# A change to a kernel

A Trainium2 kernel in raw Bass. Each change is traced through the code before it is run; then its result is given, and at the end why.

## The inputs

From the reference program:

~~~python
kernel_name = 'mk_xattn_ffn_d2_seqx_r8_9327f2'
~~~

The reference program's inputs, by name, type and shape:

~~~text
x: float32 [128, 64, 128]
ctx_1024: float32 [128, 64, 128]
L0_xattn_Wq: float32 [128, 128]
L0_xattn_bq: float32 [128]
L0_xattn_Wo: float32 [128, 128]
L0_xattn_bo: float32 [128]
L0_ffn_centroids: float32 [64, 128]
L0_ffn_expert_biases: float32 [64]
L0_ffn_Ws_up: float32 [128, 64]
L0_ffn_Ws_down: float32 [64, 128]
L0_ffn_W_up: float32 [64, 128, 64]
L0_ffn_W_down: float32 [64, 64, 128]
L1_xattn_Wq: float32 [128, 128]
L1_xattn_bq: float32 [128]
L1_xattn_Wk: float32 [128, 128]
L1_xattn_bk: float32 [128]
L1_xattn_Wv: float32 [128, 128]
L1_xattn_bv: float32 [128]
L1_xattn_Wo: float32 [128, 128]
L1_xattn_bo: float32 [128]
L1_ffn_weight: float32 [128, 128]
L1_ffn_ln_gamma: float32 [128]
L1_ffn_ln_beta: float32 [128]
~~~

## The kernel

This version passes the check below. Parts that the changes do not touch are left out, as marked.

~~~python
from contextlib import ExitStack
import numpy as np
import concourse.bass as bass
from concourse import mybir
F32 = mybir.dt.float32
F32R = mybir.dt.float32r
BF16 = mybir.dt.bfloat16
F16 = mybir.dt.float16
I32 = mybir.dt.int32
ALU = mybir.AluOpType
ACT = mybir.ActivationFunctionType
AX = mybir.AxisListType
P = 128
S = 64
D = 128
TILES = 64
H = 16
HD = D // H
E = 64
# ... lines 20 to 27 left out
def at_least(eng, sem, value):
    if isinstance(value, int) and value <= 0:
        return
    eng.wait_ge(sem, value)
# ... lines 32 to 35 left out
def pipeline(eng, count, lag, unroll, step, looped=None):
# ... lines 37 to 39 left out
    looped = count if looped is None else looped
# ... lines 41 to 53 left out
def attention(nc, cst, dram, x, ctxT, x_res, raw, held, norms, routing, shared, sem, n_tiles=TILES):
    peeled = 16
    looped = n_tiles - 16
    pieces = looped // 4 - peeled // 4
    piece = PAIRS * P // pieces
    with ExitStack() as mem:
# ... lines 60 to 64 left out
        mv = sb("a_mv", [P, 2, 2])
        ve = sb("a_ve", [P, 2, 1])
        rstd = sb("a_rstd", [P, 2, 1])
        xn = sb("a_xn", [P, 2, D])
# ... lines 69 to 91 left out
        pj = psum("pj", [P, 4, P])
        pt_in = pj[:, 3, :]
        pj_aff = pj[:, 0:2, :].rearrange("p a (b e) -> p (a b) e", e=E)
        ps = shared[:, :, 0:4 * S].rearrange("p g (h k) -> p g h k", k=S)
# ... lines 96 to 106 left out
        normed = sem("a_normed")
        biased = sem("a_biased")
        turned = sem("a_turned")
# ... lines 110 to 112 left out
        v_out = sem("a_v_out")
# ... lines 114 to 146 left out
        raw_read = sem("a_raw_read")
# ... lines 148 to 162 left out
        with nc.Block() as block:
# ... lines 164 to 206 left out
            def _(dve):
# ... lines 208 to 211 left out
                def aggregate(t, r):
                    wait_apart(dve, stats, 2 * t + 1, idle["dve"])
                    nc.vector.bn_aggr(mv[:, r % 2, :], st[:, r % 2, :]).then_inc(stats, 1)
                def norm(t, r):
                    at_least(dve, rstd_done, 2 * t + 2)
                    at_least(dve, turned, t - 1)
                    nc.vector.tensor_scalar(xn[:, r % 2, :], x_res[:, bass.ds(t, 1), :], mv[:, r % 2, 0:1],
                                            rstd[:, r % 2, :], ALU.subtract, ALU.mult).then_inc(normed, 1)
                def row_max(t, r):
                    at_least(dve, scored, t + 1)
                    nc.vector.tensor_reduce(by_group(mx[:, r % 2, :]), ps, AX.X, ALU.max).then_inc(maxed, 1)
# ... lines 223 to 231 left out
                def scale_out(t, r):
                    at_least(dve, recip, t + 1)
                    at_least(dve, o_turned, t - 1)
                    nc.vector.tensor_tensor(o[:, r % 2], po[:, :, 0:8], rden[:, r % 2, :].unsqueeze(2).to_broadcast([P, H, HD]),
                                            ALU.mult).then_inc(scaled, 1)
# ... lines 237 to 241 left out
                def route(t, r):
                    if not isinstance(t, int):
                        return
                    if t in late:
                        late[t]()
                    if t == 10:
                        at_least(dve, added, 4)
                        norms.take_stats(x_res, 0)
                    if t == 11:
                        norms.aggregate(dve, 0, idle["dve"])
                    if t == looped + 5:
                        routing.top_of(dve, 0)
                    if t == looped + 6:
                        routing.mark(dve, 0, (0, 1))
                    if t == looped + 7:
                        routing.mark(dve, 0, (2, 3))
                    if t == looped + 8:
                        routing.compare(dve, 0)
                    if looped + 9 <= t < looped + 13:
                        routing.invert(dve, 0, t - (looped + 9))
                    if t == looped + 15:
                        routing.add_up(dve, 0)
                        routing.add_eps(dve, 0)
                        routing.normalise(dve, 0)
                order = ((invert_sum, 6), (scale_out, 6), (shift, 4), (norm, 1), (add_out, 6), (stats_of, 0),
                         (aggregate, 0), (route, 0), (row_max, 3))
                turn = in_order(order, n_tiles)
# ... lines 269 to 276 left out
                def weight_mean():
                    dve.wait_ge(w_summed, 1)
                    nc.vector.tensor_scalar(cst["beta"][:], p_beta, 1.0 / (D * D), None, ALU.mult).then_inc(w_chain, 1)
# ... lines 280 to 284 left out
                def weight_round():
                    dve.wait_ge(w_chain, 4)
                    nc.vector.tensor_scalar(cst["wt"][:], wt_raw, wabs[:], 1.5 * 2 ** 23, ALU.mult, ALU.add).then_inc(w_chain, 1)
# ... lines 288 to 294 left out
                def step(t, r):
# ... lines 296 to 309 left out
                    if isinstance(t, int) and t == n_tiles + 1:
                        at_least(dve, norms.normed, 1)
                        norms.take_stats(x_res, 1)
                    if isinstance(t, int) and t == n_tiles + 2:
                        norms.aggregate(dve, 1, idle["dve"])
                nc.vector.memset(cst["ones"][:], 1.0)
# ... lines 316 to 321 left out
                pipeline(dve, n_tiles, peeled, 4, step, looped)
            @block.gpsimd
            def _(pool):
# ... lines 325 to 330 left out
                def expand(t, k):
                    at_least(pool, qk_out, t + 1)
                    at_least(pool, scored, t - 1)
                    nc.gpsimd.tensor_tensor(kx[:, k], qkT[:, k, 1].unsqueeze(2).to_broadcast([P, 2, 4, S]),
                                            cst["hmask"][:].unsqueeze(1).unsqueeze(3).to_broadcast([P, 2, 4, S]),
                                            ALU.mult).then_inc(keys, 1)
                def low_part(t, k):
                    cols = bass.ds((t // 4 - peeled // 4) * piece + (k % 2) * (piece // 2), piece // 2)
                    wait_apart(pool, high, t + k + 1, idle["pool"])
                    nc.gpsimd.tensor_tensor(cst[("wul", "wdl")[k // 2]][:, cols], raw[:, k // 2, cols],
                                            cst[("wuh", "wdh")[k // 2]][:, cols].bitcast(F32), ALU.subtract).then_inc(raw_read, 1)
                def step(t, r):
# ... lines 343 to 348 left out
                    if live(t, 3, n_tiles):
# ... lines 350 to 360 left out
                    if isinstance(t, int) and t == looped + 4:
                        routing.ends(pool, nc.gpsimd, "pool", 0)
                    if isinstance(t, int) and t == looped + 5:
                        routing.fourth_powers(pool, nc.gpsimd, "pool", 0, (0,))
                    if isinstance(t, int) and t == looped + 6:
                        routing.fourth_powers(pool, nc.gpsimd, "pool", 0, (1,))
                    if isinstance(t, int) and t == looped + 7:
                        routing.denominator(pool, nc.gpsimd, "pool", 0)
                    if isinstance(t, int) and t == looped + 8:
                        routing.low_part(pool, 0, 0)
                    if isinstance(t, int) and t == looped + 13:
                        routing.weigh_all(pool, nc.gpsimd, "pool", 0)
                    if isinstance(t, int) and t == looped + 14:
                        routing.weigh_top(pool, nc.gpsimd, "pool", 0)
                    if live(t, 0, n_tiles):
                        at_least(pool, stats, 2 * t + 2)
                        wait_apart(pool, normed, t - 1, idle["pool"])
                        nc.gpsimd.tensor_scalar(ve[:, r % 2, :], mv[:, r % 2, 1:2], 1e-5, None, ALU.add).then_inc(rstd_done, 1)
                        at_least(pool, rstd_done, 2 * t + 1)
                        nc.gpsimd.tensor_tensor(rstd[:, r % 2, :], ve[:, r % 2, :], cst["mhalf"][:], ALU.pow).then_inc(rstd_done, 1)
                    if live(t, 5, n_tiles):
                        at_least(pool, normed, t - 4)
                        nc.gpsimd.tensor_tensor(x_res[:, bass.ds(t - 5, 1), :], x_res[:, bass.ds(t - 5, 1), :],
                                                cst["boe"][:].unsqueeze(1), ALU.add).then_inc(biased, 1)
                    if isinstance(t, int) and t == looped + 16:
                        routing.gates_of(pool, nc.gpsimd, "pool", 0)
                def part(level):
                    return cst["ident"][0:3, level:level + 1]
                def bias_high():
                    pool.wait_ge(tables_landed, 16 * len(tables))
                    pool.wait_ge(o_bias_out, 1)
                    nc.gpsimd.tensor_scalar(braw[:, 0:2, :], braw[:, 0:2, :], float(S), None, ALU.mult).then_inc(parts, 1)
                    pool.wait_ge(parts, 1)
# ... lines 394 to 399 stand in the diff
                def bias_middle():
                    pool.wait_ge(parts, 4)
                    nc.gpsimd.tensor_copy(bpart[:], braw).then_inc(parts, 1)
                    pool.wait_ge(parts, 5)
                    nc.gpsimd.tensor_tensor(braw, braw, bpart[:], ALU.subtract).then_inc(parts, 1)
                def bias_add():
                    pool.wait_ge(parts, 6)
                    nc.gpsimd.tensor_scalar(bpart[:], bpart[:], part(1), None, ALU.mult).then_inc(parts, 1)
# ... lines 408 to 410 left out
                def bias_low():
                    pool.wait_ge(parts, 8)
                    nc.gpsimd.tensor_scalar(bpart[:], braw, part(2), None, ALU.mult).then_inc(parts, 1)
# ... lines 414 to 416 left out
                bias_parts = {looped: bias_high, looped + 1: bias_rest, looped + 2: bias_first, looped + 3: bias_middle,
                              looped + 9: bias_add, looped + 10: bias_add_on, looped + 11: bias_low, looped + 12: bias_low_on}
                pipeline(pool, n_tiles, peeled, 4, step, looped)
# ... lines 420 to 422 left out
            def _(act):
# ... lines 424 to 431 left out
                def probs_out(t, r):
                    at_least(act, p_turned, 2 * t + 1)
                    at_least(act, weighed, t - 1)
                    nc.scalar.copy(pT[:, r % 2, 0:4], ppT[:, 0:4, :]).then_inc(p_out, 1)
# ... lines 436 to 451 stand in the diff
                    nc.scalar.copy(oT[:, r % 2], po_turned).then_inc(o_out, 1)
                def qk_copy(t, r):
                    at_least(act, projected, t + 1)
                    at_least(act, scored, t - 1)
                    nc.scalar.activation(qkT[:, r % 2].rearrange("p i b q -> p i (b q)"), pj[:, 0:2, :], ACT.Identity,
                                         bias=cst["bqc"][:]).then_inc(qk_out, 1)
                def v_copy(t, r):
# ... lines 459 to 461 left out
                    for b in range(2):
                        for d in range(2):
                            ins = nc.scalar.copy(vx[64 * d:64 * d + 64, r % 4, :, b, d, 0:8],
                                                 pj[64 * b:64 * b + 64, 2, :].rearrange("p (a c d) -> p a c d", c=2, d=8)[:, :, d, :])
                    ins.then_inc(v_out, 1)
                def exponent(t, r):
                    at_least(act, shifted, t + 1)
                    nc.scalar.activation(prob[:, r % 2], prob[:, r % 2], ACT.Exp).then_inc(exped, 1)
                act.sem_inc(high, peeled)
                def high_part(t, k):
                    if isinstance(t, int):
                        return
                    if k == 0:
# ... lines 475 to 481 stand in the diff
                    turn(t, r)
                    if isinstance(t, int) and t == n_tiles + 2:
                        routing.gates_copy(act, pj, 0)
                    if isinstance(t, int) and t == n_tiles + 4:
                        act.wait_ge(preset_dve, 1)
                        nc.scalar.activation(warm[:], cst["mhalf"][:], ACT.Silu)
# ... lines 488 to 493 stand in the diff
                    if isinstance(t, int) and t == 0:
                        pe.wait_ge(masked, 1)
                    if isinstance(t, int) and t == 2:
                        pe.wait_ge(w_chain, 1)
                        nc.tensor.matmul(p_beta, cst["ones"][:], wabs[:], start=True, stop=True).then_inc(w_summed, 1)
                    for half in range(2):
                        for b in range(2):
                            for g in range(4):
                                rows = slice(32 * g, 32 * g + 32)
                                nc.tensor.matmul(ps[64 * b:64 * b + 64, g, :, 32 * half:32 * half + 32],
                                                 cst["maskq"][rows, half, 64 * b:64 * b + 64], cst["maskk"][rows],
                                                 start=(half == 0), stop=False)
                    for g in range(4):
                        rows = slice(32 * g, 32 * g + 32)
                        for b in range(2):
# ... lines 509 to 518 stand in the diff
                def turn_probs_on(t, r):
                    at_least(pe, p_out, 2 * t)
                    for j in range(4, 8):
                        ins = nc.tensor.transpose(ppT[:, j, :], prob[:, r % 2, 2 * j:2 * j + 2].rearrange("p a k -> p (a k)"),
                                                  cst["ident"][:])
                    ins.then_inc(p_turned, 1)
# ... lines 525 to 538 stand in the diff
                    at_least(pe, turned_out, t + 1)
                    at_least(pe, loaded[r % 4], (t // 4) * 32 + 32 if isinstance(t, int) else (t - r % 4) * 8 + 32)
                    if isinstance(t, int) and looped <= t < looped + 3:
                        pe.wait_ge((routing.half_out, routing.turned_out, routing.aff_out)[t - looped], 1)
                    nc.tensor.matmul(pj[:, 0:2, :], cst["Wq"][:], xcT[:, r % 4], start=True, stop=True)
                    nc.tensor.matmul(pj[:, 2, :], xcT[:, r % 4, 1, :], cst["Wq"][:], start=True, stop=True).then_inc(projected, 1)
                def weigh(t, r):
                    if isinstance(t, int) and t == n_tiles - 2:
                        pe.wait_ge(shifted, n_tiles)
                        pe.wait_ge(raw_read, looped - peeled)
                        pe.wait_ge(routing.x_low, 1)
                        up_ahead(nc, cst, routing, shared, range(0, 2))
                    if isinstance(t, int) and t == n_tiles - 1:
                        up_ahead(nc, cst, routing, shared, range(4, 6))
                    at_least(pe, p_out, 2 * t + 2)
                    at_least(pe, v_out, t + 1)
# ... lines 555 to 560 left out
                def out_project(t, r):
                    if isinstance(t, int) and t == n_tiles - 2:
                        up_ahead(nc, cst, routing, shared, range(2, 4))
                    if isinstance(t, int) and t == n_tiles - 1:
# ... lines 565 to 567 left out
                    if isinstance(t, int) and t == n_tiles - 1:
                        up_ahead(nc, cst, routing, shared, range(11, 12))
                order = ((weigh, 6), (turn_probs, 5), (turn_in, 2), (turn_probs_on, 5), (turn_o, 6), (project, 2),
                         (out_project, 6), (scores, 3))
                turn = in_order(order, n_tiles)
                def step(t, r):
                    if isinstance(t, int) and t == 0:
                        pe.wait_ge(preset_dve, 1)
# ... lines 576 to 581 stand in the diff
                        pe.wait_ge(w_out, 1)
                        nc.tensor.matmul(p_bias, bv1col[:].to_broadcast([P, 3]), cst["w1T"][:, 3, :], start=True, stop=False)
                        nc.tensor.matmul(p_bias, cst["ones"][0:1, 0:3], bo1row[:], start=False, stop=True).then_inc(o_bias_made, 1)
# ... lines 585 to 587 left out
                    if isinstance(t, int) and t == 2:
# ... lines 589 to 591 left out
                        nc.tensor.matmul(ppT[:, 0, :], cst["ones"][0:1, :], borow[:], start=False, stop=True)
                        nc.tensor.transpose(ppT[:, 1, 0:E], cent[:], cst["ident"][0:E, 0:E]).then_inc(bias_made, 1)
                    if isinstance(t, int) and t == 3:
                        pe.wait_ge(weights_landed, 16 * len(late_weights))
# ... lines 596 to 604 stand in the diff
        self.nc = nc
        sb = lambda name, shape: mem.enter_context(nc.sbuf_tensor(name, shape, F32))
        self.st = sb("r_st", [P, 4, 6])
        self.mv = sb("r_mv", [P, 4, 2])
# ... lines 609 to 611 left out
        self.xn = sb("r_xn", [P, 4, D])
# ... lines 613 to 615 left out
        self.normed = sem("r_normed")
# ... lines 617 to 620 left out
    def aggregate(self, dve, c, idle):
        wait_apart(dve, self.stats, 2 * c + 1, idle)
        for j in range(4):
            ins = self.nc.vector.bn_aggr(self.mv[:, j, :], self.st[:, j, :])
# ... lines 625 to 629 left out
    def roots(self, pool, half, c, idle):
        ops = self.nc.gpsimd
        wait_apart(pool, self.stats, 2 * c + 2, idle)
        ops.tensor_scalar(self.ve[:], self.mv[:, :, 1], 1e-5, None, ALU.add).then_inc(self.rstd_done, 1)
        wait_apart(pool, self.rstd_done, 2 * c + 1, idle)
        ops.tensor_tensor(self.rstd[:], self.ve[:], half[:].to_broadcast([P, 4]), ALU.pow).then_inc(self.rstd_done, 1)
    def centre(self, x_res, c):
        ops = self.nc.gpsimd
        ops.tensor_tensor(self.xc[:], x_res[:, bass.ds(c * 4, 4), :], self.mv[:, :, 0:1].to_broadcast([P, 4, D]),
                          ALU.subtract).then_inc(self.centred, 1)
    def scale(self, pool, c, idle):
# ... lines 641 to 643 left out
        ops.tensor_tensor(self.xn[:], self.xc[:], self.rstd[:].unsqueeze(2).to_broadcast([P, 4, D]), ALU.mult).then_inc(self.normed, 1)
class Routing:
    SPREAD = 4
    def __init__(self, nc, mem, sem, cst, raw, norms):
        self.nc, self.cst, self.norms = nc, cst, norms
# ... lines 649 to 680 left out
        self.turned = sem("r_turned")
# ... lines 682 to 690 left out
        self.powers = sem("r_powers")
        self.summed = sem("r_summed")
        self.inverted = sem("r_inverted")
# ... lines 694 to 699 stand in the diff
        self.stored = sem("r_stored")
        self.spread = [sem(f"r_spread{k}") for k in range(self.SPREAD)]
        self.idle = {e: sem(f"r_idle_{e}") for e in ("dve", "act", "pool", "sp", "pe")}
    def turn_in(self, pe, pt, c):
        at_least(pe, self.norms.normed, c + 1)
        at_least(pe, self.g_out, c)
        for j in range(4):
            ins = self.nc.tensor.transpose(pt[:, j, :], self.norms.xn[:, j, :], self.cst["ident"][:])
        ins.then_inc(self.turned, 1)
# ... lines 709 to 717 stand in the diff
    def await_turned(self, eng, c):
        wait_apart(eng, self.turned, c + 1, self.idle["pool"])
    def turned_copy(self, act, pt, c):
        at_least(act, self.turned, c + 1)
        self.nc.scalar.copy(self.xs, pt[:])
    def high_part(self, act, pt, b):
        self.nc.scalar.copy(self.xh[:, b, :], pt[:].rearrange("p j t -> p (j t)")).then_inc(self.turned_out, 1)
# ... lines 725 to 728 left out
    def affinities(self, pe, pt_aff, c):
        at_least(pe, self.turned_out, c + 1)
        for j in range(4):
            ins = self.nc.tensor.matmul(pt_aff[:, j, :], self.xs[:, j, :], self.cst["centT"][:], start=True, stop=True)
        ins.then_inc(self.affine, 1)
    def affinities_out(self, act, pt_aff, c):
        at_least(act, self.affine, c + 1)
        self.nc.scalar.copy(self.aff, pt_aff)
        self.nc.scalar.activation(self.th, pt_aff, ACT.Tanh, scale=0.125).then_inc(self.aff_out, 1)
    def ends(self, eng, ops, name, c):
# ... lines 739 to 742 left out
        ops.tensor_scalar(self.uv[:, 1], self.th, -1.0, 1.0, ALU.mult, ALU.add).then_inc(self.powers, 1)
    def fourth_powers(self, eng, ops, name, c, times=(0, 1)):
        for k in times:
            wait_apart(eng, self.powers, 3 * c + 1 + k, self.idle[name])
            ops.tensor_tensor(self.uv, self.uv, self.uv, ALU.mult).then_inc(self.powers, 1)
# ... lines 748 to 767 left out
        ins = self.nc.vector.reciprocal(self.gate[:, tile, :], self.den[:, tile, :])
# ... lines 769 to 773 left out
    def weigh_all(self, eng, ops, name, c):
        wait_apart(eng, self.inverted, c + 1, self.idle[name])
        ops.tensor_tensor(self.w_all, self.uv[:, 0], self.gate, ALU.mult).then_inc(self.weighed, 1)
    def weigh_top(self, eng, ops, name, c):
        wait_apart(eng, self.compared, c + 1, self.idle[name])
        wait_apart(eng, self.weighed, 2 * c + 1, self.idle[name])
        ops.tensor_tensor(self.w_top, self.w_all, self.chosen, ALU.mult).then_inc(self.weighed, 1)
# ... lines 781 to 786 left out
    def normalise(self, dve, c):
        wait_apart(dve, self.added_up, 2 * c + 2, self.idle["dve"])
        self.nc.vector.reciprocal(self.wrec, self.wsum_e).then_inc(self.normaliser, 1)
    def gates_of(self, eng, ops, name, c):
        wait_apart(eng, self.normaliser, c + 1, self.idle[name])
        ops.tensor_tensor(self.cw, self.w_top, self.wrec.unsqueeze(2).to_broadcast([P, 4, E]), ALU.mult).then_inc(self.gates, 1)
    def turn_gates(self, pe, pt, c):
        wait_apart(pe, self.gates, c + 1, self.idle["pe"])
        wait_apart(pe, self.aff_out, c + 1, self.idle["pe"])
        for j in range(4):
            ins = self.nc.tensor.transpose(pt[0:E, j, :], self.cw[:, j, :], self.cst["ident"][:])
        ins.then_inc(self.g_turned, 1)
    def gates_copy(self, act, pt, c):
        at_least(act, self.g_turned, c + 1)
        at_least(act, self.stored, 16 * c)
        self.nc.scalar.copy(self.cwF, pt[0:E]).then_inc(self.g_out, 1)
# ... lines 803 to 818 left out
def experts(nc, cst, x_res, norms, routing, entry, y_mean, y_rstd, shared, sem, chunks=TILES // 4):
# ... lines 820 to 824 left out
    with ExitStack() as mem:
# ... lines 826 to 837 left out
        py = psum("e_py", [P, 512])
        pt = psum("e_pt", [P, 4, P])
        pt_aff = pt[:, 0:2, :].rearrange("p a (b e) -> p (a b) e", e=E)
# ... lines 841 to 872 left out
        with nc.Block() as block:
            @block.gpsimd
            def _(pool):
# ... lines 876 to 878 left out
                def y_root(c):
                    after(y_stats, 2 * c + 2)
                    nc.gpsimd.tensor_scalar(y_ve[:], y_mv[:, :, 1:2], 1e-5, None, ALU.add).then_inc(y_eps, 1)
                    nc.gpsimd.tensor_tensor(y_mean[:, bass.ds(c * 4, 4)], y_mv[:, :, 0], cst["ones"][:, 0:4],
                                            ALU.mult).then_inc(y_rooted, 1)
# ... lines 884 to 943 left out
            def _(dve):
# ... lines 945 to 963 left out
                def step(n, r, chunk):
                    i = r % GROUPS
                    if live(n, 0, turns) and i < FULL:
# ... lines 967 to 971 left out
                        nc.vector.tensor_tensor(flat(m[r % 3][:]), flat(pu[r % 3]), flat(gt[i % SPREAD]), ALU.mult).then_inc(gated, 1)
# ... lines 973 to 1057 left out
            def _(pe):
# ... lines 1059 to 1061 left out
                        ins = nc.tensor.transpose(pt[:, j, :], yT[:, j * P:(j + 1) * P], cst["ident"][:])
# ... lines 1063 to 1082 left out
                def step(n, r, chunk):
# ... lines 1084 to 1104 left out
                    if i == 13 and exists(c + 1):
                        wait_apart(pe, y_added, c, idle["pe"])
                        routing.turn_gates(pe, pt, c + 1)
# ... lines 1108 to 1111 left out
def dft_tables():
    f = np.concatenate([np.arange(S // 2 + 1), np.arange(1, S // 2)])
    second = np.arange(S) > S // 2
    angle = 2 * np.pi * np.outer(f, np.arange(S)) / S
    cos, sin = np.cos(angle), np.sin(angle)
    weight = np.where((f == 0) | (f == S // 2), 1.0, 2.0)[:, None] / S
    sign = np.where(second, -1.0, 1.0)[:, None]
    alone = ((f == 0) | (f == S // 2))[:, None]
    rows = lambda m: np.kron(np.eye(2), m).reshape(2, S, P).transpose(1, 0, 2).reshape(P, P)
# ... lines 1121 to 1126 left out
class Entry:
    def __init__(self, nc, held, ctx, sem):
        self.nc, self.ctx = nc, ctx
        self.cin = held[:, 0:1024].rearrange("p (r j d) -> p r j d", r=4, j=2)
        self.xn = held[:, 1024:1536].rearrange("p (r j d) -> p r j d", r=2, j=2)
        self.yT = held[:, 1536:2048]
        self.loaded = [sem(f"n_loaded{r}") for r in range(4)]
        self.normed = sem("n_normed")
    def load(self, sp, n):
        sp.dma_start(self.cin[:, n % 4], self.ctx[2 * n:2 * n + 2].rearrange("a p d -> p a d")).then_inc(self.loaded[n % 4], 16)
    def norm_in(self, x_res, y_mean, y_rstd, n):
        for j in range(2):
            t = 2 * n + j
            ins = self.nc.vector.tensor_scalar(self.xn[:, n % 2, j], x_res[:, t, :], y_mean[:, t:t + 1], y_rstd[:, t:t + 1],
                                               ALU.subtract, ALU.mult)
        ins.then_inc(self.normed, 1)
    def transforms(self, shared, n):
        return shared[:, n % 2].rearrange("p (j i d) -> p j i d", j=2, i=2)
    def transform(self, pe, cst, pf, n):
        pe.wait_ge(self.normed, n + 1)
        pe.wait_ge(self.loaded[n % 4], 16 * (n // 4 + 1))
        for j in range(2):
            for i, src in enumerate((self.xn[:, n % 2, j], self.cin[:, n % 4, j])):
                ins = self.nc.tensor.matmul(pf[:, j, i, :], src, cst["dft"][:, 0:P], start=True, stop=True)
        return ins
def tail(nc, cst, entry, x_res, y_mean, y_rstd, xnT, amax, shared, sem):
    N = TILES // 2
    STEPS = N + 14
    SLOTS = 8
    APART = 8
    DRAINED = N - 10
    G = 8
    EXT = S + TOP - DELAYS
    LAST = slice(TILES - 4, TILES)
    LAST_GROUP = N // 4 - 1
    CHAIN_STEP = N + 3
    BY_DVE = (0, 2, 4, 6)
    cin, xn = entry.cin, entry.xn
    with ExitStack() as mem:
# ... lines 1166 to 1175 left out
        e = sb("l_e", [P, 2, S])
        w = sb("l_w", [P, 2, S])
# ... lines 1178 to 1184 left out
        mv = sb("l_mv", [P, 2, 2, 2])
        ve = sb("l_ve", [P, 2, 2])
        rstd = sb("l_rstd", [P, 2, 2])
        neg = sb("l_neg", [P, 2, 2])
# ... lines 1189 to 1196 left out
        py = psum("l_py", [P, 2, D])
        pt = psum("l_pt", [P, 2, P])
# ... lines 1199 to 1201 left out
        loaded, normed = entry.loaded, entry.normed
# ... lines 1203 to 1229 left out
        ready = sem("l_ready")
# ... lines 1231 to 1238 left out
        def on(s, lag):
            return 0 <= s - lag < N
        def group(s, lag):
            return (s - lag) // 4 if s >= lag and (s - lag) % 4 == 0 and (s - lag) // 4 < N // 4 else None
        def gated(n, i):
            slot, k = n % SLOTS, n % 4
            return nc.gpsimd.tensor_tensor(rr[:, n % 2, i].rearrange("p j (h d) -> p j h d", d=HD),
                                           qkv[:, slot, :, 3, :].rearrange("p j (h d) -> p j h d", d=HD),
                                           cf[:, (n // 4) % 2, i, 2 * k:2 * k + 2, :].unsqueeze(3).to_broadcast([P, 2, H, HD]), ALU.mult)
        with nc.Block() as block:
            @block.sync
            def _(sp):
                for n in range(4, N):
# ... lines 1252 to 1254 left out
            def _(pool):
                for s in range(STEPS):
                    if on(s, 3):
# ... lines 1258 to 1260 left out
                        nc.gpsimd.tensor_tensor(pp[:, n % 2], qkv[:, n % SLOTS, :, 1, :].unsqueeze(1).to_broadcast([P, 2, 2, D]),
                                                qkv[:, n % SLOTS, :, 0:4:2, :].rearrange("p j c d -> p c j d"),
                                                ALU.mult).then_inc(products, 1)
                    if on(s, 9):
# ... lines 1265 to 1267 left out
                        gated(n, 0)
                        gated(n, 1).then_inc(mixed, 1)
# ... lines 1270 to 1280 stand in the diff
                        nc.gpsimd.tensor_scalar(y_ve[:], y_mv[:, :, 1], 1e-5, None, ALU.add).then_inc(y_rooted, 1)
                        nc.gpsimd.tensor_tensor(y_mean[:, LAST], y_mv[:, :, 0], cst["ones"][:, 0:4], ALU.mult).then_inc(y_rooted, 1)
                        pool.wait_ge(y_rooted, 2)
# ... lines 1284 to 1286 left out
            def _(dve):
# ... lines 1288 to 1292 left out
                def shift(g):
                    dve.wait_ge(top, g + 1)
                    nc.vector.tensor_tensor(e[:], ext[:, :, 0:S], m8[:, :, TOP - DELAYS:TOP - DELAYS + 1].to_broadcast([P, 2, S]),
# ... lines 1296 to 1301 left out
                def choose(g):
                    dve.wait_ge(marked, g + 1)
                    at_least(dve, w_turned, g)
                    nc.vector.tensor_tensor(w[:], rep[:, :, 0:S], ext[:, :, 0:S], ALU.not_equal).then_inc(chosen, 1)
                def keep(g):
                    dve.wait_ge(chosen, g + 1)
                    dve.wait_ge(exped, g + 1)
                    nc.vector.tensor_tensor(w[:], w[:], e[:], ALU.mult).then_inc(kept, 1)
# ... lines 1310 to 1315 left out
                def scale(g):
                    dve.wait_ge(recip, g + 1)
                    nc.vector.tensor_tensor(w[:], w[:], wrec[:].unsqueeze(2).to_broadcast([P, 2, S]), ALU.mult).then_inc(weights, 1)
# ... lines 1319 to 1322 left out
                def next_in(n):
                    if not 2 <= n < N:
                        return
                    if n == N - 2:
# ... lines 1327 to 1335 left out
                for s in range(STEPS):
# ... lines 1337 to 1344 left out
                    if on(s, 11):
# ... lines 1346 to 1359 left out
                    if on(s, 11):
# ... lines 1361 to 1365 left out
                        ins.then_inc(stats, 1)
                        dve.wait_ge(stats, 2 * n + 1)
                        for j in range(2):
# ... lines 1369 to 1376 stand in the diff
                        add_up(g)
                        invert_sum(g)
                        scale(g)
                    if on(s, 4) and s != CHAIN_STEP:
# ... lines 1381 to 1387 left out
                    if s == CHAIN_STEP - 1:
                        sum_up(N - 1)
                    if on(s, 13) and s - 13 < DRAINED:
                        n = s - 13
                        dve.wait_ge(z_turned, n + 1)
                        nc.vector.tensor_scalar(xnT[:, 2 * n * P:2 * (n + 1) * P], pt[:].rearrange("p j t -> p (j t)"),
                                                cst["ln_gamma"][:], cst["ln_beta"][:], ALU.mult, ALU.add).then_inc(z_out, 1)
                        largest(n)
                    if on(s, 14) and s - 14 >= DRAINED:
# ... lines 1397 to 1400 left out
                    if s == 4:
                        dve.wait_ge(y_added, 1)
                        nc.vector.memset(ext[:, :, S:], SENTINEL).then_inc(preset, 1)
# ... lines 1404 to 1412 left out
            def _(act):
                for s in range(STEPS):
# ... lines 1415 to 1423 left out
                    if on(s, 1) and s - 1 not in BY_DVE:
# ... lines 1425 to 1429 left out
                    def exponent(k):
# ... lines 1431 to 1437 left out
                    if k is not None and k != LAST_GROUP:
                        exponent(k)
                    if s == CHAIN_STEP:
                        exponent(LAST_GROUP)
                    if on(s, 10):
                        n = s - 10
                        act.wait_ge(inverted, n + 1)
                        at_least(act, o_projected, n - 1)
# ... lines 1446 to 1464 stand in the diff
                        at_least(act, products, n - SLOTS + 1)
                        for tiles in ((0, 1), (1, 2)) if n < APART else ((0, 2),):
# ... lines 1467 to 1469 left out
                            nc.scalar.copy(qkv[S:, n % SLOTS, some, 0, :], pq[0:S, some, 1, :])
                            nc.scalar.copy(qkv[0:S, n % SLOTS, some, 0, :], pq[S:, some, 1, :]).then_inc(q_out, tiles[1] - tiles[0])
            @block.tensor
            def _(pe):
                def correlate(k):
# ... lines 1475 to 1479 left out
                    for i in range(2):
                        ins = nc.tensor.matmul(ext[:, :, 0:S], sums[:, k % 2, i, :], cst["idft_corr"][:, i * P:i * P + P],
                                               start=(i == 0), stop=(i == 1))
                    ins.then_inc(correlated, 1)
                def turn_weights(g):
                    pe.wait_ge(weights, g + 1)
                    at_least(pe, w_out, g)
                    nc.tensor.transpose(pw, w[:].rearrange("p b d -> p (b d)"), cst["ident"][:]).then_inc(w_turned, 1)
# ... lines 1488 to 1493 left out
                def stay_busy(count):
                    for _ in range(count):
                        nc.tensor.matmul(pf[0][:, 0, 0, :], cst["ident"][:], cst["ident"][:], start=True, stop=True)
                for s in range(STEPS):
                    if on(s, 11):
# ... lines 1499 to 1514 left out
                    if on(s, 1):
# ... lines 1516 to 1521 left out
                    if s == 1:
                        for j in range(4):
                            ins = nc.tensor.transpose(pd[:, j, :], entry.yT[:, j * P:(j + 1) * P], cst["ident"][:])
                        ins.then_inc(y_turned, 1)
                    if on(s, 10):
# ... lines 1527 to 1536 left out
                    if on(s, 13):
# ... lines 1538 to 1541 left out
                        for j in range(2):
                            ins = nc.tensor.transpose(pt[:, j, :], zn[:, n % 2, j, :], cst["ident"][:])
# ... lines 1544 to 1546 left out
                    if on(s, 2):
# ... lines 1548 to 1559 left out
def ternary(nc, cst, x_res, xnT, amax, out, shared, sem):
    CHUNKS = TILES // 4
    BY_DVE = (0, 1, 5, 9, 13)
    with ExitStack() as mem:
# ... lines 1564 to 1571 left out
        py = [shared[:, i].rearrange("p (j d) -> p j d", j=4) for i in range(4)]
# ... lines 1573 to 1582 left out
        with nc.Block() as block:
            @block.vector
            def _(dve):
                nc.vector.tensor_reduce(gcol[:], amax[:], AX.X, ALU.max).then_inc(chain, 1)
                dve.wait_ge(chain, 1)
                nc.vector.tensor_scalar(diag[:], cst["ident"][:], gcol[:], None, ALU.mult).then_inc(chain, 1)
# ... lines 1589 to 1592 left out
                nc.vector.tensor_scalar(bound[:, 0:1], gall[:], edge, None, ALU.mult)
                nc.vector.tensor_scalar(bound[:, 1:2], gall[:], -edge, None, ALU.mult).then_inc(chain, 1)
# ... lines 1595 to 1601 left out
                def add_rows(c, first, last, product):
                    nc.vector.scalar_tensor_tensor(res[:, c, first:last].rearrange("p j d -> p (j d)"),
                                                   product.rearrange("p j d -> p (j d)"), cst["beta"][:],
                                                   x_res[:, 4 * c + first:4 * c + last, :].rearrange("p j d -> p (j d)"),
                                                   ALU.mult, ALU.add).then_inc(summed, 1)
# ... lines 1607 to 1621 left out
            def _(pe):
                def stay_busy(count):
                    for _ in range(count):
                        nc.tensor.matmul(py[3][:, 0, :], cst["ident"][:], cst["ident"][:], start=True, stop=True)
                stay_busy(2)
                pe.wait_ge(chain, 2)
                nc.tensor.matmul(pg[:, 0:P], cst["ones"][:], diag[:], start=True, stop=True).then_inc(across, 1)
# ... lines 1629 to 1671 left out
def two_layers(nc, d, out):
    with ExitStack() as mem:
        def sb(name, shape, dt=F32):
            return mem.enter_context(nc.sbuf_tensor(name, shape, dt))
        def sem(name):
            return mem.enter_context(nc.semaphore(name))
# ... lines 1678 to 1686 left out
        cst = {name: sb(name, shape, dt) for name, (shape, dt) in shapes.items()}
# ... lines 1688 to 1695 left out
        shared = mem.enter_context(nc.psum_tensor("shared", [P, 4, 512], F32))
# ... lines 1697 to 1707 left out
        ternary(nc, cst, x_res, xnT2, amax, out.rearrange(rows, p=2), shared, sem)
# ... lines 1709 to 1735 left out
~~~

## The check

Each version is built for the chip and then run in the instruction-level simulator with its race detector on. The run must end, and the outputs must be finite and agree with the reference within bounds. A version can fail by a data race, a semaphore race, a deadlock, NaN or inf, wrong values, a read of memory that it has not written, or a refusal by the build. The simulator fills memory that was never written with NaN and refuses most reads of bytes that still belong to an earlier tile. The race detector takes semaphore waits and drains, with what follows from them, as order. Queue order serves between TensorE's matmuls and transposes, except in the row-tile case below; on another engine it does not order a compute instruction's write after an earlier compute instruction's read, whatever the distance. It also counts as data races, when nothing orders them, two engines on one PSUM bank and 32-partition quadrant, reads included; two matmuls from different row tiles of one tiling mode into one bank and quadrant; and two Pool instructions in which different Q7 cores both read or both write the same 16 partitions, the cores being counted from each operand's start partition. A wait on an engine's compute instruction covers its earlier compute instructions. Most reads of SBUF or PSUM bytes last written under another tensor's name are refused, padding included.

## Change 1, to the kernel above

~~~diff
--- before.py
+++ after.py
@@ -394,6 +394,7 @@
                     nc.gpsimd.tensor_copy(bpart[:], braw).then_inc(parts, 1)
                 def bias_rest():
                     pool.wait_ge(parts, 2)
+                    pool.wait_ge(normed, looped + 1)
                     nc.gpsimd.tensor_tensor(braw, braw, bpart[:], ALU.subtract).then_inc(parts, 1)
                 def bias_first():
                     nc.gpsimd.tensor_scalar(cst["bias3"][0:3], bpart[:], part(0), None, ALU.mult).then_inc(parts, 1)
@@ -436,16 +437,17 @@
                 def probs_out_on(t, r):
                     at_least(act, p_turned, 2 * t + 2)
                     nc.scalar.copy(pT[:, r % 2, 4:8], ppT[:, 4:8, :]).then_inc(p_out, 1)
+                def routed_copy(t, r):
+                    if isinstance(t, int) and t == looped:
+                        act.wait_ge(raw_read, looped - peeled)
+                    if isinstance(t, int) and looped <= t < looped + 2:
+                        routing.pair_out(act, pj, t - looped)
+                    if isinstance(t, int) and t == looped + 2:
+                        routing.affinities_out(act, pj_aff, 0)
                 def turned_copy(t, r):
                     at_least(act, turned, t + 1)
                     at_least(act, projected, t - 3)
                     nc.scalar.copy(xcT[:, r % 4, 0, :], pt_in).then_inc(turned_out, 1)
-                    if isinstance(t, int) and t == looped:
-                        act.wait_ge(raw_read, looped - peeled)
-                    if isinstance(t, int) and looped <= t < looped + 2:
-                        routing.pair_out(pj, t - looped)
-                    if isinstance(t, int) and t == looped + 2:
-                        routing.affinities_out(act, pj_aff, 0)
                 def o_copy(t, r):
                     at_least(act, o_turned, t + 1)
                     at_least(act, wo_done, t - 1)
@@ -475,7 +477,7 @@
                         at_least(act, raw_landed, 16 * 10)
                     cols = bass.ds(((t - k) // 4 - peeled // 4) * piece + (k % 2) * (piece // 2), piece // 2)
                     nc.scalar.copy(cst[("wuh", "wdh")[k // 2]][:, cols], raw[:, k // 2, cols]).then_inc(high, 1)
-                order = ((high_part, 0), (turned_copy, 2), (probs_out, 5), (o_copy, 6), (probs_out_on, 5), (exponent, 4), (qk_copy, 2),
+                order = ((high_part, 0), (routed_copy, 2), (turned_copy, 2), (probs_out, 5), (o_copy, 6), (probs_out_on, 5), (exponent, 4), (qk_copy, 2),
                          (v_copy, 2))
                 turn = in_order(order, n_tiles)
                 def step(t, r):
@@ -488,6 +490,8 @@
                 pipeline(act, n_tiles, peeled, 4, step, looped)
             @block.tensor
             def _(pe):
+                def stay_warm():
+                    nc.tensor.matmul(ps[:, 0, 0, :], cst["ones"][:], cst["ones"][:, 0:S], start=True, stop=True)
                 def scores(t, r):
                     at_least(pe, shifted, t)
                     at_least(pe, keys, t + 1)
@@ -509,10 +513,19 @@
                             ins = nc.tensor.matmul(ps[64 * b:64 * b + 64, g], qkT[rows, r % 2, 0, b], kx[rows, r % 2, b],
                                                    start=False, stop=True)
                     ins.then_inc(scored, 1)
+                def route(t):
+                    if isinstance(t, int) and looped <= t < looped + 2:
+                        pe.wait_ge(v_out, t)
+                        routing.turn_pair(pj, t - looped)
+                    if isinstance(t, int) and t == looped + 2:
+                        pe.wait_ge(v_out, t)
+                        routing.affinities(pe, pj_aff, 0)
                 def turn_probs(t, r):
                     at_least(pe, exped, t + 1)
                     at_least(pe, p_out, 2 * t - 1)
                     for j in range(4):
+                        if j == 2:
+                            route(t + 3)
                         ins = nc.tensor.transpose(ppT[:, j, :], prob[:, r % 2, 2 * j:2 * j + 2].rearrange("p a k -> p (a k)"),
                                                   cst["ident"][:])
                     ins.then_inc(p_turned, 1)
@@ -525,14 +538,15 @@
                 def turn_in(t, r):
                     at_least(pe, normed, t + 1)
                     at_least(pe, v_out, t)
-                    if isinstance(t, int) and looped <= t < looped + 2:
-                        routing.turn_pair(pj, t - looped)
-                    if isinstance(t, int) and t == looped + 2:
-                        routing.affinities(pe, pj_aff, 0)
                     nc.tensor.transpose(pt_in, xn[:, r % 2, :], cst["ident"][:]).then_inc(turned, 1)
+                    if isinstance(t, int) and t < 2:
+                        stay_warm()
                 def turn_o(t, r):
                     if isinstance(t, int) and t == n_tiles - 1:
                         up_ahead(nc, cst, routing, shared, range(6, 9))
+                    if isinstance(t, int) and t == n_tiles - 4:
+                        pe.wait_ge(v_out, n_tiles)
+                        routing.turn_gates(pe, pj, 0)
                     at_least(pe, scaled, t + 1)
                     nc.tensor.transpose(po_turned, o[:, r % 2].rearrange("p h d -> p (h d)"), cst["ident"][:]).then_inc(o_turned, 1)
                 def project(t, r):
@@ -576,6 +590,7 @@
                         for k in range(WARMING):
                             nc.tensor.matmul(ps[:, k % 4, 0:2].rearrange("p h k -> p (h k)"), cst["ones"][:], cst["ones"][:],
                                              start=True, stop=True)
+                        stay_warm()
                         pe.wait_ge(first_landed, 16 * len(first))
                     if isinstance(t, int) and t == 5:
                         pe.wait_ge(bias_out, 1)
@@ -596,9 +611,6 @@
                         for k in range(4):
                             ins = nc.tensor.transpose(ppT[:, 4 + k, :], w1[:, k, :], cst["ident"][:])
                         ins.then_inc(w_turned, 1)
-                    if isinstance(t, int) and t == n_tiles + 2:
-                        pe.wait_ge(v_out, n_tiles)
-                        routing.turn_gates(pe, pj, 0)
                 pipeline(pe, n_tiles, peeled, 4, step, looped)
 class ChunkNorm:
     def __init__(self, nc, mem, sem):
@@ -694,6 +706,7 @@
         self.weighed = sem("r_weighed")
         self.added_up = sem("r_added_up")
         self.normaliser = sem("r_normaliser")
+        self.pair_turned = sem("r_pair_turned")
         self.gates = sem("r_gates")
         self.g_turned = sem("r_g_turned")
         self.g_out = sem("r_g_out")
@@ -709,9 +722,9 @@
     def turn_pair(self, pt, k):
         for j in range(2):
             ins = self.nc.tensor.transpose(pt[:, j, :], self.norms.xn[:, 2 * k + j, :], self.cst["ident"][:])
-        if k == 1:
-            ins.then_inc(self.turned, 1)
-    def pair_out(self, pt, k):
+        ins.then_inc((self.pair_turned, self.turned)[k], 1)
+    def pair_out(self, act, pt, k):
+        act.wait_ge((self.pair_turned, self.turned)[k], 1)
         self.nc.scalar.copy(self.xs[:, 2 * k:2 * k + 2, :], pt[:, 0:2, :])
         ins = self.nc.scalar.copy(self.xh[:, 0, 256 * k:256 * k + 256], pt[:, 0:2, :].rearrange("p j t -> p (j t)"))
         ins.then_inc((self.half_out, self.turned_out)[k], 1)
@@ -1270,11 +1283,12 @@
                     lag = 11 if s < CHAIN_STEP else 12
                     if on(s, lag) and s != CHAIN_STEP:
                         n = s - lag
-                        pool.wait_ge(ready, n + 1)
+                        pool.wait_ge(ready, 2 * n + 1)
                         at_least(pool, z_normed, n - 1)
                         nc.gpsimd.tensor_tensor(rstd[:, n % 2], ve[:, n % 2], cst["mhalf"][:].to_broadcast([P, 2]),
                                                 ALU.pow).then_inc(rooted, 1)
                         pool.wait_ge(rooted, 2 * n + 1)
+                        pool.wait_ge(ready, 2 * n + 2)
                         nc.gpsimd.tensor_tensor(offset[:, n % 2], neg[:, n % 2], rstd[:, n % 2], ALU.mult).then_inc(rooted, 1)
                     if s == 6:
                         pool.wait_ge(y_stats, 2)
@@ -1369,8 +1383,8 @@
                             ins = nc.vector.bn_aggr(mv[:, n % 2, j, :], st[:, n % 2, j, :])
                         ins.then_inc(stats, 1)
                         dve.wait_ge(stats, 2 * n + 2)
-                        nc.vector.tensor_scalar(neg[:, n % 2], mv[:, n % 2, :, 0], -1.0, None, ALU.mult)
                         nc.vector.tensor_scalar(ve[:, n % 2], mv[:, n % 2, :, 1], 1e-3, None, ALU.add).then_inc(ready, 1)
+                        nc.vector.tensor_scalar(neg[:, n % 2], mv[:, n % 2, :, 0], -1.0, None, ALU.mult).then_inc(ready, 1)
                     if g is not None:
                         choose(g)
                         keep(g)
@@ -1446,19 +1460,25 @@
                         nc.scalar.copy(oT[:, n % 2], po[:]).then_inc(o_out, 1)
                     if g is not None:
                         factors_out()
-                    if on(s, 12):
-                        n = s - 12
+                    def normalise(n):
                         act.wait_ge(rooted, 2 * n + 2)
                         at_least(act, z_turned, n - 1)
                         for j in range(2):
                             ins = nc.scalar.activation(zn[:, n % 2, j, :], x_res[:, 2 * n + j, :], ACT.Identity,
                                                        bias=offset[:, n % 2, j:j + 1], scale=rstd[:, n % 2, j:j + 1])
                         ins.then_inc(z_normed, 1)
-                    if on(s, 13) and s - 13 >= DRAINED:
-                        n = s - 13
+                    def stretch(n):
                         act.wait_ge(z_turned, n + 1)
                         nc.scalar.activation(xnT[:, 2 * n * P:2 * (n + 1) * P], pt[:], ACT.Identity,
                                              bias=cst["ln_beta"][:], scale=cst["ln_gamma"][:]).then_inc(z_out, 1)
+                    if on(s, 12) and s - 12 == N - 1:
+                        stretch(N - 2)
+                        normalise(N - 1)
+                    else:
+                        if on(s, 12):
+                            normalise(s - 12)
+                        if on(s, 13) and s - 13 >= DRAINED:
+                            stretch(s - 13)
                     if on(s, 2):
                         n = s - 2
                         at_least(act, mixed, n - SLOTS + 1)
~~~

### Trace

1. The diff, hunk by hunk.
   - Pool `bias_rest`: one added wait, `normed >= looped + 1`.
   - ACT: the routing block moves out of `turned_copy` into a new `routed_copy`, placed before it at the same lag 2. `pair_out` now takes `act`.
   - PE: `stay_warm` writes `ps[:, 0, 0, :]` (bank 0 of `shared`). It is called once after the WARMING matmuls and in `turn_in` for t = 0 and 1.
   - PE: `route(t + 3)` runs inside `turn_probs` at j == 2, with a `v_out` wait. The block leaves `turn_in`. It touches `pj`.
   - PE: `turn_gates` moves from the end of step `n_tiles + 2` into `turn_o` at t = `n_tiles - 4`. It writes `pj`.
   - Routing: new semaphore `pair_turned`. `turn_pair` increments `(pair_turned, turned)[k]`, and `pair_out` waits on the same.
   - Tail: `ready` counts two per n, `ve` before `neg`, and Pool's waits become `2n + 1` and `2n + 2`.
   - Tail ACT: at s - 12 == N - 1, `stretch(N - 2)` comes before `normalise(N - 1)`.

2. `bias_rest`. `looped` = 64 - 16 = 48, so the wait is `normed >= 49` at Pool step 49. Can it deadlock? `norm(48)` runs in DVE step 49 and needs `rstd_done >= 98`, given by Pool in step 48, and `turned >= 47`. Ahead of it in DVE step 49 are `invert_sum(43)`, `scale_out(43)` and `shift(45)`. These lead to PE `weigh(43)`, first in PE step 49, and to `scores(45)` of PE step 48, whose `keys >= 46` come from the `live(t, 3, n_tiles)` part of Pool step 48. The printed links lead to nothing later than Pool step 48, so no cycle appears.

3. `stay_warm`. Shapes: `ones` [128,128] stationary, 64 moving columns, output [128,64], all legal. `turn_in(0)` and `turn_in(1)` run in PE steps 2 and 3. Could it overwrite live scores? `scores(0)` comes in step 3 after `turn_in(1)`, and its `start=(half == 0)` matmuls overwrite. `row_max(0)` needs `scored >= 1`, so it reads later. Homes of `p_beta` and `p_bias` are in lines left out, so a start-up conflict on bank 0 cannot be decided here.

4. `route`: timing and data. `turn_probs(t)` has lag 5, so at step s it calls `route(s - 2)`, the same index as `turn_in`. At step 50 it is `route(48)`, with t = 45 in `turn_probs`. Is `norms.xn` written before `turn_pair` reads it, now that the `normed >= 49` wait no longer precedes it? `v_out >= 48` means `v_copy(47)`, which follows `project(47)`, `turn_in(47)`, `normed >= 48` and `rstd_done >= 96`, a Pool instruction of step 47. A wait on it covers Pool's earlier work. Chunk 0's statistics are taken at t = 10 and 11; the scale line itself is left out. Nothing printed opens this.

5. `route`: is `pj` free when it writes? `v_out >= 48` covers `v_copy(47)` and the earlier `qk_copy(47)` on ACT, the last readers of `pj[:, 0:3]`, and the earlier `turned_copy(47)`. That side is ordered.

6. What happens after `route(48)`? Facts: `pj = psum("pj", [P, 4, P])` has 4 × 128 fp32 values = 2048 bytes per partition, one bank. `pt_in = pj[:, 3, :]` lies in that same bank, on all 128 partitions.
   - PE at step 50: `turn_pair(pj, 0)` writes `pj[:, 0:2]` and raises `pair_turned` to 1; then the `ppT` transposes j = 2 and 3; then `turn_in(48)`.
   - `turn_in(48)` waits `normed >= 49` and `v_out >= 48`, then transposes into `pt_in`.
   - ACT at step 50: `routed_copy(48)` waits `raw_read >= 32` and `pair_turned >= 1`, then `pair_out` reads `pj[:, 0:2]` twice and raises `half_out`.

7. Does anything order ACT's reads of `pj[:, 0:2]` against PE's write of `pj[:, 3]`? `half_out` is awaited only in `project`, which stands after `turn_in` in PE's order. `v_out >= 48` was already met before `route`, so it cannot carry the new read. `normed >= 49` comes from DVE `norm(48)`, which needs `rstd_done >= 98` and `turned >= 47`; neither depends on `pair_out(0)`. The added Pool wait in `bias_rest` only makes Pool wait for `normed`; it puts nothing after `half_out`. So PE may write the bank while ACT reads it.

8. Did the earlier order close this? In the earlier text `turn_pair` and the `pt_in` transpose were both issued before `turned`, and ACT read only after `turned >= t + 1`; PE then held at `half_out` before `project`. Both PE writes were therefore before both ACT reads. The move of the read ahead of `turned_copy`, released by `pair_turned`, removes exactly that order.

9. The same at the next trips. At step 51, `turn_pair(pj, 1)` raises `routing.turned`, ACT reads `pj[:, 0:2]`, and `turn_in(49)` waits only `normed >= 50` and `v_out >= 49`. At step 52, `affinities` raises `affine`, ACT copies `pj_aff` and takes Tanh of it, and `turn_in(50)` writes `pt_in` with no wait on `aff_out`. All three trips have the gap. The Trainium skill's PSUM page says collisions go by bank and 32-partition quadrant, with disjoint columns colliding too.

10. `turn_gates` in `turn_o(60)` runs at step 66, the same step as before. `v_out >= 64` covers the last `pj` readers. `gates` comes from Pool step 64 via DVE step 63, without ACT step 66, so no cycle is seen.

11. Tail `ready`: after n, DVE has made 2n + 2 increments. For n = 0 Pool waits 1 for `ve` and 2 for `neg`; for n = 31, 63 and 64. The values match.

12. Tail ACT at s = N + 11 = 43: `stretch(30)` waits `z_turned >= 31`, from PE's lag-13 block of step 43, fed by `normalise(30)` at ACT step 42. `normalise(31)` then needs `z_turned >= 30`. No cycle is visible.

13. Weighing. No hang or shape fault stands out in the printed lines. The bank overlap of steps 6 to 9 lacks order on every schedule, since no chain of waits links `pair_out` with `turn_in`. The forecast is a data race report on the `pj` bank, between ACT's `pair_out` read and PE's `pt_in` transpose, first at step 50.

Verdict before the run: it fails with a data race (chance of passing: 5 in 100).

### Result

The version failed with a data race.

~~~text
PsumBankConflict: PSUM bank conflict (core 0): Activation READ(pj) and the earlier PE WRITE(pj) both use PSUM bank 4, partitions 0-31, and nothing orders them: the earlier instruction is PE instruction #2469 and engine Activation is only synchronized with PE instructions through #2466.
Prior Instruction I-4001 :  PE Matmult wait:S[a_v_out]>=48 out=[dt.float32@pj_set+384:[[512, 128], [1, 128]]] in=[dt.float32@ident_set:[[128, 128], [1, 128]], dt.float32@a_xn_set:[[256, 128], [1, 128]]] start_tensor_calc=True stop_tensor_calc=True is_transpose=True tile_size=(128, 128) tile_position=(0, 0)  update:S[a_turned]++1
Current Instruction I-2315 : ACT TensorCopy wait:S[r_pair_turned]>=1 out=[dt.float32@raw_set:[[8448, 128], [1, 256]]] in=[dt.float32@pj_set:[[512, 128], [1, 256]]] 
~~~

## Trying a fix

Steps 6 to 9 found it. PE #2469, waiting `a_v_out` >= 48, is `turn_in(48)` writing `pj` at offset 384; ACT is known ordered only after #2466, the last transpose of `turn_pair(pj, 0)`. The three output waits must precede the `pt_in` write, so they move from `project`.

~~~diff
--- before.py
+++ after.py
@@ -539,4 +539,6 @@
                     at_least(pe, normed, t + 1)
                     at_least(pe, v_out, t)
+                    if isinstance(t, int) and looped <= t < looped + 3:
+                        pe.wait_ge((routing.half_out, routing.turned_out, routing.aff_out)[t - looped], 1)
                     nc.tensor.transpose(pt_in, xn[:, r % 2, :], cst["ident"][:]).then_inc(turned, 1)
                     if isinstance(t, int) and t < 2:
@@ -553,6 +555,4 @@
                     at_least(pe, turned_out, t + 1)
                     at_least(pe, loaded[r % 4], (t // 4) * 32 + 32 if isinstance(t, int) else (t - r % 4) * 8 + 32)
-                    if isinstance(t, int) and looped <= t < looped + 3:
-                        pe.wait_ge((routing.half_out, routing.turned_out, routing.aff_out)[t - looped], 1)
                     nc.tensor.matmul(pj[:, 0:2, :], cst["Wq"][:], xcT[:, r % 4], start=True, stop=True)
                     nc.tensor.matmul(pj[:, 2, :], xcT[:, r % 4, 1, :], cst["Wq"][:], start=True, stop=True).then_inc(projected, 1)
~~~

For t = 48, 49 and 50, PE now writes `pt_in` only after ACT's routed reads of `pj`. Those reads stand before `turned_copy` and need only the earlier `route` and `raw_read` >= 32, so no cycle appears. `project` follows in PE order and stays covered. The remaining risk is a later fault that this one hid, in the moved `turn_gates`, the tail's `ready` counts or a left-out line. A pass is likely. Chance of passing: 88 in 100.

The patched version passed the check.

The pass bears out the cause, and the patch cures the fault: at t = 48, 49 and 50 the bank's next write waits for ACT's reads. It was not run on a chip. "The three output waits must precede the `pt_in` write" is too strong, as step 8's order also closes it. The waits now also hold `turn_probs_on` and `turn_o`, which stood ahead of them and could lawfully overlap these reads; the early `route` and `routed_copy` stay. No hunk was tested alone.

## Why change 1 failed

The deciding rule, in the check and in the Trainium skill's PSUM page, is that two engines conflict by bank and 32-partition quadrant. Before the change, `at_least(act, turned, t + 1)` put both PE writes ahead of the reads.

A chip is exposed too: by that page nothing arbitrates, overlap raises `PSUM_COLLISION`, and the reader mostly gets wrong data. Whether the two overlap in time there is not run.

The trace in hindsight. The forecast before the first run was right. Steps 6 to 8 decided it. Step 9's repeats at t = 49 and 50 follow from the code but were not seen to fail, since the check stopped first. Step 3 left the homes of `p_beta` and `p_bias` open, step 4 rested on a left-out scale line, and step 2 followed printed links only. The patched version keeps `stay_warm`, the `bias_rest` wait, the tail and the `turn_pair` without a `normed` wait directly ahead of it, so its pass settles the doubts of steps 2, 3 and 4 for the simulator.

To carry over. When a PSUM read is released earlier by a new semaphore, list the other engines' accesses to any column of the same bank and quadrant, and find for each the order that puts it wholly before or wholly after the read; here `half_out` held `project` but not the `pt_in` transpose ahead of it.
